# A change to a kernel

A Trainium2 kernel in raw Bass for eight cores. Each change is traced through the code before it is run; then its result is given, and at the end why.

## The inputs

From the reference program:

~~~python
kernel_name = 'mk_recurrent_d1_jaxref_4096_6a0637'
def setup_inputs(seed: int = 0):
    np.random.seed(seed)
    _w = jnp.asarray
    def _L0_attn_setup():
        import math
        import jax, jax.numpy as jnp
        import numpy as np
        B, T, E = (2, 2048, 4096)
        H, HKV = (32, 8)
        DH = E // H
        G = H // HKV
        ROPE_THETA = 500000.0
        ROPE_FACTOR = 32.0
        HI_FREQ_FACTOR = 4.0
        LO_FREQ_FACTOR = 1.0
        ORIG_CTX = 8192
        def _rope_cos_sin(t_len):
            inv_freq = 1.0 / ROPE_THETA ** (jnp.arange(0, DH, 2, dtype=jnp.float32) / DH)
            wavelen = 2.0 * math.pi / inv_freq
            cut_lo = ORIG_CTX / HI_FREQ_FACTOR
            cut_hi = ORIG_CTX / LO_FREQ_FACTOR
            inv_freq = jnp.where(wavelen > cut_hi, inv_freq / ROPE_FACTOR, inv_freq)
            smooth = (ORIG_CTX / wavelen - LO_FREQ_FACTOR) / (HI_FREQ_FACTOR - LO_FREQ_FACTOR)
            smoothed = (1.0 - smooth) * inv_freq / ROPE_FACTOR + smooth * inv_freq
            is_medium = ~(wavelen < cut_hi) & ~(wavelen > cut_lo)
            inv_freq = jnp.where(is_medium, smoothed, inv_freq)
            pos = jnp.arange(t_len, dtype=jnp.float32)
            freqs = pos[:, None] * inv_freq[None, :]
            emb = jnp.concatenate([freqs, freqs], axis=-1)
            return (jnp.cos(emb), jnp.sin(emb))
        def _rotate_half(x):
            x1, x2 = jnp.split(x, 2, axis=-1)
            return jnp.concatenate([-x2, x1], axis=-1)
        key = jax.random.key(seed)
        kx, kq, kk, kv, ko = jax.random.split(key, 5)
        w = lambda k, shape: jax.random.normal(k, shape, jnp.float32) * 0.02
        return {'x': jax.random.normal(kx, (B, T, E), jnp.float32), 'Wq': w(kq, (E, E)), 'Wk': w(kk, (HKV * DH, E)), 'Wv': w(kv, (HKV * DH, E)), 'Wo': w(ko, (E, E))}
    _L0_attn_in = _L0_attn_setup()
    def _L0_ffn_setup():
        import jax, jax.numpy as jnp
        import numpy as np
        ALPHA = 32
        R = 16
        SCALING = ALPHA / R
        key = jax.random.key(seed)
        k1, k2, k3, k4 = jax.random.split(key, 4)
        B_, S, D = (4, 2048, 4096)
        H, r, O = (8, R, 4096)
        x = jax.random.normal(k1, (B_, S, D), dtype=jnp.float32)
        A = jax.random.normal(k2, (H, r, D), dtype=jnp.float32) * 0.02
        Bm = jax.random.normal(k3, (H, O, r), dtype=jnp.float32) * 0.02
        Wr = jax.random.normal(k4, (H, D), dtype=jnp.float32) * 0.02
        br = jnp.zeros((H,), dtype=jnp.float32)
        return {'x': x, 'A': A, 'B': Bm, 'Wr': Wr, 'br': br}
    _L0_ffn_in = _L0_ffn_setup()
    _d = {
        "L0_attn_x": _L0_attn_in["x"],
        "L0_attn_Wq": _L0_attn_in["Wq"],
        "L0_attn_Wk": _L0_attn_in["Wk"],
        "L0_attn_Wv": _L0_attn_in["Wv"],
        "L0_attn_Wo": _L0_attn_in["Wo"],
        "L0_ffn_A": _L0_ffn_in["A"],
        "L0_ffn_B": _L0_ffn_in["B"],
        "L0_ffn_Wr": _L0_ffn_in["Wr"],
        "L0_ffn_br": _L0_ffn_in["br"],
    }
    _x0 = _d["L0_attn_x"]
    _d["L0_attn_x"] = jax.random.normal(jax.random.fold_in(jax.random.key(seed), 1), (8, 2048, 4096), dtype=_x0.dtype)
    del _x0
    return _d
~~~

## The kernel

This version passes the check below. Parts that the changes do not touch are left out, as marked.

~~~python
import math
import numpy as np
from contextlib import ExitStack
import concourse.bass as bass
import concourse.mybir as mybir
from concourse.bass_utils import run_bass_kernel_spmd
F32 = mybir.dt.float32
BF16 = mybir.dt.bfloat16
AF = mybir.ActivationFunctionType
ALU = mybir.AluOpType
AX = mybir.AxisListType
ISQ = 1.0 / math.sqrt(128.0)
LN_EPS = 1e-5
MASKED = -1.0e30
T, E, HKV, GQ = 2048, 4096, 8, 4
NH = HKV * GQ
NEC, TBL, TCH = E // 128, T // 128, T // 512
NSTEP = 16 * NH
LAG = 3
XS = 7
RING = 12
NPR = 7
GROUP_SLICES = (
    [[("Q", 4 * h + 1), ("K", h + 1), ("Q", 4 * h + 2), ("V", h + 1), ("Q", 4 * h + 3), ("Q", 4 * h + 4)]
     for h in range(HKV - 1)]
    + [[("Q", 29), ("Q", 30), ("Q", 31)]]
)
FIRST = 3
SLICES = [("K", 0), ("V", 0), ("A", 0)] + [s for g in GROUP_SLICES for s in g]
NSL = len(SLICES)
LAST_ROW = 50
def piece_table():
    out, base = [], FIRST * 128
    for g, slices in enumerate(GROUP_SLICES):
        chunks = 4 * len(slices)
        halves = 2 * (LAST_ROW if g == HKV - 1 else 64)
        w = [0.0]
        for i in range(halves):
            w.append(w[-1] + 1.0)
        ends = []
        for k in range(1, chunks):
            at = min(range(3, halves - 4, 4), key=lambda i: abs(w[i] / w[-1] - k / chunks))
            ends.append(max(at, ends[-1] + 4 if ends else 3))
        limit = halves - 4 - (halves - 4 - 3) % 4
        for k in range(chunks - 2, -1, -1):
            ends[k] = min(ends[k], limit)
            limit = ends[k] - 4
        ends.append(halves)
        lo = 0
        for k, hi in enumerate(ends):
            for i in range(lo, hi):
                a = round(32 * (w[i] - w[lo]) / (w[hi] - w[lo]))
                b = round(32 * (w[i + 1] - w[lo]) / (w[hi] - w[lo]))
                out.append((base + 32 * k + a, base + 32 * k + b))
            lo = hi
        for i in range(halves, 128):
            out.append((base + 32 * chunks, base + 32 * chunks))
        base += 32 * chunks
    return out
PIECES = piece_table()
ENDS = [[] for _ in range(NSTEP + LAG + 4)]
MIDDLE = {}
USED = {}
for _hs, (_a, _b) in enumerate(PIECES):
    for _m in range(_a, _b):
        if _m % 32 == 31:
            ENDS[_hs // 2].append(_m // 32)
            MIDDLE[_m // 32] = _hs % 2 == 0
        if _m % 128 >= 96 and _m % 4 == 3:
            USED[8 * (_m // 128) + (_m % 32) // 4] = _hs // 2
IN_EIGHTHS = 12
BEFORE = 28
LOADS = [[] for _ in range(NSTEP + LAG + 4)]
for _e in range(BEFORE, 8 * NSL):
    LOADS[max(USED.get(_e - RING, 0), 0)].append(_e)
def unit(s, b):
    hg, r = divmod(s, 16)
    return 24 * hg + (r if r < 8 else 8 + 2 * (r - 8)) + b
def units(s):
    return 1 if s % 16 < 8 else 2
def unit_cols(s, b):
    n = (s % 16 + 1) * 128
    return min(n - 1024 * b, 1024)
NU = 24 * NH
def pv_of(step):
    s0 = step - LAG
    if s0 < 0 or s0 >= NSTEP or s0 % 2 == 0:
        return None
    return s0 // 2
def pvs_before(step):
    return max(0, min(step - LAG, NSTEP) // 2)
def open_chunk(step):
    hs = 2 * step + 1
    if hs >= len(PIECES) or PIECES[hs][0] >= 128 * NSL:
        return None
    return PIECES[hs][0] // 32
def pv_bank(k):
    ci = open_chunk(2 * k + 1 + LAG)
    return k % 2 if ci is None else 1 - ci % 2
def chunk_name(ci):
    kind, i = SLICES[ci // 4]
    return kind, 4 * i + ci % 4
EVENTS = []
for _tc in range(4):
    EVENTS += [("K", _tc), ("Q", _tc)]
EVENTS += [chunk_name(_ci) for _ci in range(4, 4 * NSL) if chunk_name(_ci)[0] != "A"]
EVI = {n: i for i, n in enumerate(EVENTS)}
ROPED, TURNED = {}, {}
for _n in EVENTS:
    if _n[0] == "V":
        TURNED[_n] = ("d_vt%d" % (EVI[_n] % 2), 16 * (len(TURNED) // 2 + 1))
    else:
        ROPED[_n] = len(ROPED) + 1
FIRST8 = [0, 1, 2, 4, 5, 6, 3, 7]
BANK8 = [2, 3, 4, 5, 6, 7, 0, 1]
ORDER = FIRST8 + list(range(8, 4 * NEC))
POS = {n: i for i, n in enumerate(ORDER)}
WBANK = [2, 3, 4, 5, 0, 1]
def w_bank(n):
    return BANK8[POS[n]] if n < 8 else WBANK[(n - 8) % 6]
def b_bank(n):
    return BANK8[POS[n]] if n < 8 else 6 + n % 2
def gt_slot(n):
    return POS[n] % 8
RELOADS = [[] for _ in range(NSTEP + 8)]
for _tc in range(4):
    for _i in range(4):
        _s = max(i for i in range(NSTEP) if 4 * NSL - 4 + _tc in ENDS[i]) + 1 + _i if _tc < 3 else NSTEP
        RELOADS[_s].append((_tc, _i))
RELOADS[NSTEP - 4].append((4, 0))
RELOADS[NSTEP].append((5, 0))
class Sems:
    NAMES = (
        "d_con d_x0 d_x1 d_x2 d_x3 d_x4 d_x5 d_x6 d_s0 d_s1 d_s2 d_s3 d_s4 d_s5 d_s6 d_s7 d_s8 d_s9 d_s10 d_s11 "
        "d_q0a d_q0b d_cs0 d_cs1 d_cs2 d_cs3 d_bc0 d_bc1 d_o00 d_o01 d_o02 d_o03 d_o10 d_o11 d_o12 d_o13 "
        "d_o20 d_o21 d_o22 d_o23 d_lows d_vt0 d_vt1 "
        "d_tr0 d_tr1 d_tr2 d_tr3 d_tr4 d_tr5 d_tr6 d_ctx0 d_ctx1 d_low d_xT0 d_xT1 d_xT2 d_xT3 "
        "d_in0 d_in1 d_in2 d_in3 d_in4 d_in5 d_in6 "
        "d_o0 d_o1 d_o2 d_o3 d_o4 d_o5 d_o6 d_o7 "
        "v_con v_bn v_agg v_rec v_nmr s_std s_aff g_aff t_tr s_xev t_wfree "
        "t_R s_lg t_r1 v_rmx s_rex v_rrc v_rsc t_r2 v_sc8 t_ex s_scE v_lows "
        "t_proj t_q0 s_evac v_rot v_rope t_S v_mx v_nb s_exp v_sum v_rcp v_rhi v_rlo g_diag t_pv v_rb v_ctx "
        "t_B s_silu t_W v_gate g_add"
    ).split()
    def __init__(self, ctx, nc):
        self.h = {n: ctx.enter_context(nc.semaphore(n)) for n in self.NAMES}
    def __getitem__(self, name):
        return self.h[name]
def build_nc():
    nc = bass.Bass("TRN2", target_bir_lowering=False)
    dtt = nc.dram_tensor
    x_tok = dtt("x_tok", [T, E], F32, kind="ExternalInput").ap()
    xT = dtt("xT", [E, T], F32, kind="ExternalInput").ap()
    wq = dtt("wq", [NH * 128, E], F32, kind="ExternalInput").ap()
# ... lines 155 to 170 left out
    with ExitStack() as ctx:
        sb, ps = nc.sbuf_tensor, nc.psum_tensor
        S = Sems(ctx, nc)
# ... lines 174 to 178 left out
        rsw = ctx.enter_context(sb("rsw", [128, 512], BF16))
        id_b = ctx.enter_context(sb("id_b", [128, 128], BF16))
        ones = ctx.enter_context(sb("ones", [128, 128], BF16))
        mask = ctx.enter_context(sb("mask", [128, 128], BF16))
        st = ctx.enter_context(sb("st", [128, 128], F32))
        rhi = ctx.enter_context(sb("rhi", [128, 8], BF16))
        cosb, sinb, lows = wreg[:, 6144:8192], wreg[:, 8192:10240], wreg[:, 8192:10240]
        bigv = big.rearrange("p (c t) -> p c t", t=T)
        with ExitStack() as c1:
            q0w = c1.enter_context(sb("q0w", [128, E], BF16))
            wr_b = c1.enter_context(sb("wr_b", [128, NEC * 8], BF16))
            id_f = c1.enter_context(sb("id_f", [128, 128], F32))
            ee_b = c1.enter_context(sb("ee_b", [8, 128], BF16))
            br_s = c1.enter_context(sb("br_s", [8, 1], F32))
            xb = [c1.enter_context(sb("xb%d" % i, [128, 1024], BF16)) for i in range(3)]
            with ExitStack() as c1x:
                xs = [c1x.enter_context(sb("xs%d" % i, [128, 1024], F32)) for i in range(XS)]
            lg = c1.enter_context(sb("lg", [8, 512], F32))
            rex = c1.enter_context(sb("rex", [128, 64], F32))
            sc8 = c1.enter_context(sb("sc8", [8, T], BF16))
            scE = [c1.enter_context(sb("scE%d" % i, [128, 512], F32)) for i in range(2)]
            lowc = c1.enter_context(sb("lowc", [128, T], BF16))
        with ExitStack() as c2:
            v0 = c2.enter_context(sb("v0", [128, T], BF16))
# ... lines 203 to 212 left out
            _v0 = c3.enter_context(sb("v0_again", [128, T], BF16))
            gt = [c3.enter_context(sb("gt%d" % i, [128, 512], F32)) for i in range(8)]
            w2 = c3.enter_context(sb("w2", [128, E], BF16))
            xt = [c3.enter_context(sb("xt%d" % i, [128, 512], F32)) for i in range(4)]
        kk, vv = [k0, k1], [v0, v1]
        ww = [wreg[:, 0:4096], wreg[:, 4096:8192], w2[:, 0:4096]]
        with ExitStack() as p1:
            tp = [p1.enter_context(ps("tp%d" % i, [128, 1024], BF16)) for i in range(3)]
            kacc = p1.enter_context(ps("kacc", [128, 512], F32))
            qacc = p1.enter_context(ps("qacc", [128, 512], F32))
            racc = p1.enter_context(ps("racc", [128, 512], F32))
            aux0 = p1.enter_context(ps("aux0", [128, 512], F32))
            aux1 = p1.enter_context(ps("aux1", [128, 512], F32))
        with ExitStack() as p2:
            pb = [p2.enter_context(ps("pb%d" % i, [128, 512], F32)) for i in range(2)]
            psS = p2.enter_context(ps("psS", [128, 6 * 512], F32))
        with ExitStack() as p3:
            pw = [p3.enter_context(ps("pw%d" % i, [128, 512], F32)) for i in range(8)]
        SB0 = (0, 53)
        C_EPS, C_RMX, C_RSM, C_RRC = 106, 108, 112, 116
        NM, NB, SM, RS, RC, RL = 0, 12, 24, 40, 48, 56
        def ring_dst(e):
            return wreg[:, (e % RING) * 512:(e % RING) * 512 + 512]
        def ring_w(sl, c):
            o = ((8 * sl + c // 4) % RING) * 512 + (c % 4) * 128
            return wreg[:, o:o + 128]
        def xnt(c, tc):
            return big[:, c * T + tc * 512:c * T + tc * 512 + 512]
        def bc_w(n):
            eb = n // 4
            src = k0 if eb < 16 else v0
            return src[:, eb % 16 * 128:eb % 16 * 128 + 128]
        def load_eighth(e, n):
            if n >= RING:
                sl, j = divmod(n - RING, 8)
                if j == 7:
                    e.wait_ge(S["t_proj"], 4 * sl + 4)
                else:
                    e.wait_ge(S["t_wfree"], 7 * sl + j + 1)
            kind, i = SLICES[n // 8]
            e.dma_start(out=ring_dst(n), in_=wsrc[kind][128 * i:128 * i + 128, 512 * (n % 8):512 * (n % 8) + 512]
                        ).then_inc(S["d_s%d" % (n % RING)], 16)
        def load_tables(e, tc):
            c = slice(512 * tc, 512 * tc + 512)
            e.dma_start(out=cosb[:, c], in_=cos_t[:, c]).then_inc(S["d_cs%d" % tc], 16)
            e.dma_start(out=sinb[:, c], in_=sin_t[:, c]).then_inc(S["d_cs%d" % tc], 16)
        def load_wo(e, eb, part):
            e.dma_start(out=ww[eb % 3][:, 1024 * part:1024 * part + 1024],
                        in_=wo[128 * eb:128 * eb + 128, 1024 * part:1024 * part + 1024]
                        ).then_inc(S["d_o%d%d" % (eb % 3, part)], 16)
        def head_q(s):
            hg, r = divmod(s, 16)
            o = ((4 * hg + r // 4) % 6) * 512 + (r % 4) * 128
            return qr[:, o:o + 128]
        def normalised(e, g):
            tb, q = divmod(g, 4)
            if q in (0, 3):
                e.wait_ge(S["s_aff"], 2 * tb + (1 if q == 0 else 2))
            else:
                e.wait_ge(S["g_aff"], 2 * tb + q)
        def attention_over(e):
            e.wait_ge(S["t_pv"], NSTEP // 2)
            e.wait_ge(S["v_ctx"], NSTEP // 2)
            e.wait_ge(S["d_ctx0"], 16 * NSTEP // 4)
            e.wait_ge(S["d_ctx1"], 16 * NSTEP // 4)
        def run_sync(e):
# ... lines 279 to 296 left out
            for s in range(NSTEP):
# ... lines 298 to 310 left out
                if s == 448 + LAST_ROW + 1:
                    e.wait_ge(S["v_rope"], len(ROPED))
                    e.wait_ge(S["d_low"], 16)
                    e.dma_start(out=lows, in_=lowd[:, :]).then_inc(S["d_lows"], 16)
# ... lines 315 to 321 left out
        def turn_v(e, name):
            h, tc = divmod(name[1], 4)
            e.wait_ge(S["s_evac"], EVI[name] + 1)
            if h >= 2 and tc == 0:
                e.wait_ge(S["t_pv"], 32 * (h - 1))
            e.dma_start_transpose(
                out=vv[h % 2].rearrange("p (j d) -> p j d", d=128)[:, 4 * tc:4 * tc + 4, :],
                in_=raw[EVI[name] % 2][:, :]).then_inc(S[TURNED[name][0]], 16)
        def run_vector(e):
            e.memset(ones[:], 1.0)
            e.memset(st[:, C_EPS:C_EPS + 1], LN_EPS).then_inc(S["v_con"], 1)
            e.wait_ge(S["d_con"], 80)
            e.tensor_copy(id_b[:], id_f[:]).then_inc(S["v_con"], 1)
            e.tensor_copy(wr_b[:], xs[5][:, 0:NEC * 8]).then_inc(S["v_con"], 1)
            e.tensor_copy(mask[:], xs[5][:, 512:640]).then_inc(S["v_con"], 1)
            e.tensor_copy(ee_b[:], xs[5][0:8, 256:384]).then_inc(S["v_con"], 1)
            def stats(tb, q):
                g, b0 = 4 * tb + q, SB0[tb % 2]
                e.wait_ge(S["d_x%d" % (g % XS)], 16 * (g // XS + 1))
                for i in range(2):
                    o = b0 + 12 * q + 6 * i
                    ins = e.bn_stats(st[:, o:o + 6], xs[g % XS][:, 512 * i:512 * i + 512])
                if q == 3:
                    ins.then_inc(S["v_bn"], 1)
            def rope(name):
                kind, n = name
                tc = n % 4
                src = raw[EVI[name] % 2]
                cs, sn = cosb[:, 512 * tc:512 * tc + 512], sinb[:, 512 * tc:512 * tc + 512]
                if kind == "K":
                    h = n // 4
                    dst = kk[h % 2][:, 512 * tc:512 * tc + 512]
                else:
                    dst = qr[:, n % 6 * 512:n % 6 * 512 + 512]
                e.wait_ge(S["s_evac"], EVI[name] + 1)
                if EVI[name] < 8:
                    e.wait_ge(S["d_cs%d" % tc], 32)
                if ROPED[name] > 1:
                    e.wait_ge(S["v_rope"], ROPED[name] - 1)
                e.tensor_tensor(rsw[0:64, :], src[64:128, :], sn[64:128, :], ALU.mult)
                e.tensor_tensor(rsw[64:128, :], src[0:64, :], sn[0:64, :], ALU.mult)
                if kind == "K" and h >= 2:
                    e.wait_ge(S["t_S"], 96 * (h - 1))
                if kind == "Q" and n >= 6:
                    s_old = 16 * ((n - 6) // 4) + 4 * ((n - 6) % 4) + 3
                    e.wait_ge(S["t_S"], unit(s_old, units(s_old) - 1) + 1)
                e.tensor_tensor(dst, src[:], cs, ALU.mult).then_inc(S["v_rot"], 1)
                e.wait_ge(S["v_rot"], ROPED[name])
                e.tensor_tensor(dst, dst, rsw[:], ALU.add).then_inc(S["v_rope"], 1)
            for tb in range(TBL):
                b0 = SB0[tb % 2]
# ... lines 373 to 376 left out
                stats(tb, 2)
                stats(tb, 3)
                e.wait_ge(S["v_bn"], tb + 1)
                e.bn_aggr(st[:, agg:agg + 2], st[:, b0:b0 + 48]).then_inc(S["v_agg"], 1)
                e.wait_ge(S["s_std"], tb + 1)
                e.reciprocal(st[:, rstd:rstd + 1], st[:, std:std + 1]).then_inc(S["v_rec"], 1)
                e.wait_ge(S["v_rec"], tb + 1)
                e.scalar_tensor_tensor(st[:, nmr:nmr + 1], st[:, agg:agg + 1], -1.0, st[:, rstd:rstd + 1],
                                       ALU.mult, ALU.mult).then_inc(S["v_nmr"], 1)
                if i == 3 and tc >= 0:
                    rope(("K", tc))
                if i == 1 and tc >= 1:
                    rope(("Q", tc - 1))
            rope(("Q", 2))
            rope(("K", 3))
            rope(("Q", 3))
            e.wait_ge(S["s_aff"], 2 * TBL)
            e.wait_ge(S["g_aff"], 2 * TBL)
            for tc in range(4):
                e.wait_ge(S["t_r1"], tc + 1)
                e.reduce_max(st[:, C_RMX:C_RMX + 4], aux0[:, 0:32].rearrange("p (a b) -> p a b", b=8),
                             axis=AX.X, negate=True).then_inc(S["v_rmx"], 1)
                e.wait_ge(S["s_rex"], tc + 1)
                e.reciprocal(st[:, C_RRC:C_RRC + 4], st[:, C_RSM:C_RSM + 4]).then_inc(S["v_rrc"], 1)
                e.wait_ge(S["v_rrc"], tc + 1)
                for i in range(4):
                    ins = e.tensor_scalar(rex[:, 32 + 8 * i:40 + 8 * i], rex[:, 8 * i:8 * i + 8],
                                          st[:, C_RRC + i:C_RRC + i + 1], 8.0, ALU.mult, ALU.mult)
                ins.then_inc(S["v_rsc"], 1)
                e.wait_ge(S["t_r2"], tc + 1)
                e.tensor_copy(sc8[:, tc * 512:tc * 512 + 512], aux1[0:8, :]).then_inc(S["v_sc8"], 1)
            for tc in range(4):
                e.wait_ge(S["s_scE"], tc + 1)
                e.wait_ge(S["t_proj"], 8 + tc + 1)
                e.tensor_tensor(lowc[:, tc * 512:tc * 512 + 512], pb[(8 + tc) % 2][:], scE[tc % 2][:],
                                ALU.mult).then_inc(S["v_lows"], 1)
            def row_maximum(s, b):
                u, n = unit(s, b), unit_cols(s, b)
                o = u % 3 * 1024
                e.wait_ge(S["t_S"], u + 1)
                e.reduce_max(st[:, NM + u % 12:NM + u % 12 + 1], psS[:, o:o + n], axis=AX.X,
                             negate=True).then_inc(S["v_mx"], 1)
            for s in range(NSTEP + LAG + 2):
                if s < NSTEP:
                    row_maximum(s, 0)
                if pv_of(s - 1) is not None:
                    k = pv_of(s - 1)
                    e.wait_ge(S["t_pv"], k + 1)
                    if k >= 2:
                        e.wait_ge(S["d_ctx%d" % (k % 2)], 16 * (k // 2))
                    o = pb[pv_bank(k)]
                    if k:
                        e.wait_ge(S["v_ctx"], k)
                    e.tensor_copy(rbs[:], o[:, 256:512]).then_inc(S["v_rb"], 1)
                    e.wait_ge(S["v_rb"], k + 1)
                    e.tensor_tensor(cst[k % 2][:], o[:, 0:256], rbs[:], ALU.mult).then_inc(S["v_ctx"], 1)
                if 1 <= s <= NSTEP:
                    for ci in ENDS[s - 1]:
                        if chunk_name(ci)[0] != "V":
                            rope(chunk_name(ci))
                if s < NSTEP and units(s) == 2:
                    u = unit(s, 1)
                    row_maximum(s, 1)
                    e.wait_ge(S["v_mx"], u + 1)
                    e.tensor_tensor(st[:, NB + s % 12:NB + s % 12 + 1],
                                    st[:, NM + (u - 1) % 12:NM + (u - 1) % 12 + 1],
                                    st[:, NM + u % 12:NM + u % 12 + 1], ALU.min).then_inc(S["v_nb"], 1)
                if s >= 1 and (s - 1) % 2 == 1 and s - 1 < NSTEP:
                    k = (s - 1) // 2
                    u0, u1 = unit(s - 2, 0), unit(s - 1, units(s - 1) - 1)
                    rc = st[:, RC + 2 * (k % 4):RC + 2 * (k % 4) + 2]
                    e.wait_ge(S["s_exp"], u1 + 1)
                    if k >= 4:
                        e.wait_ge(S["g_diag"], k - 3)
                    sm = st[:, SM + u0 % 16:SM + u1 % 16 + 1]
                    if units(s - 1) == 2:
                        rs = st[:, RS + 2 * (k % 4):RS + 2 * (k % 4) + 2]
                        e.reduce_sum(rs, sm.rearrange("p (a b) -> p a b", b=2), axis=AX.X).then_inc(S["v_sum"], 1)
                        e.wait_ge(S["v_sum"], 4 * (k // 8) + k % 8 - 3)
                        e.reciprocal(rc, rs).then_inc(S["v_rcp"], 1)
                    else:
                        e.reciprocal(rc, sm).then_inc(S["v_rcp"], 1)
                    hi = rhi[:, 2 * (k % 4):2 * (k % 4) + 2]
                    e.wait_ge(S["v_rcp"], k + 1)
                    e.tensor_copy(hi, rc).then_inc(S["v_rhi"], 1)
                    e.wait_ge(S["v_rhi"], k + 1)
                    e.tensor_tensor(st[:, RL + 2 * (k % 4):RL + 2 * (k % 4) + 2], rc, hi, ALU.subtract
                                    ).then_inc(S["v_rlo"], 1)
            for p, n in enumerate(ORDER):
                e.wait_ge(S["t_W"], p + 1)
# ... lines 467 to 469 left out
        def run_scalar(e):
            def xevac(g):
                tb, q = divmod(g, 4)
                e.wait_ge(S["t_tr"], g + 1)
                e.copy(bigv[:, 8 * q:8 * q + 8, tb * 128:tb * 128 + 128],
                       tp[g % 3].rearrange("p (c t) -> p c t", t=128)).then_inc(S["s_xev"], 1)
            def norm(g):
                b0 = SB0[g // 4 % 2]
                if g >= 3:
                    e.wait_ge(S["t_tr"], g - 2)
                e.activation(xb[g % 3][:], xs[g % XS][:], AF.Identity, bias=st[:, b0 + 52:b0 + 53],
                             scale=st[:, b0 + 51:b0 + 52]).then_inc(S["s_aff"], 1)
            def evac(name, bank):
                i = EVI[name]
                if i >= 2:
                    old = EVENTS[i - 2]
                    if old[0] == "V":
                        e.wait_ge(S[TURNED[old][0]], TURNED[old][1])
                    else:
                        e.wait_ge(S["v_rope"], ROPED[old])
                e.activation(raw[i % 2][:], bank[:], AF.Copy, bias=0.0,
                             scale=ISQ if name[0] == "K" else 1.0).then_inc(S["s_evac"], 1)
            def evac_k0(tc):
                e.wait_ge(S["t_proj"], tc + 1)
                evac(("K", tc), kacc)
            def evac_q0(tc):
                e.wait_ge(S["t_q0"], tc + 1)
                evac(("Q", tc), qacc)
            def evac_ring(ci):
                e.wait_ge(S["t_proj"], ci + 1)
                evac(chunk_name(ci), pb[ci % 2])
            e.wait_ge(S["v_con"], 1)
            for tb in range(TBL):
                b0 = SB0[tb % 2]
                i, tc = tb % 4, tb // 4 - 1
                e.wait_ge(S["v_agg"], tb + 1)
                e.activation(st[:, b0 + 50:b0 + 51], st[:, b0 + 49:b0 + 50], AF.Sqrt,
                             bias=st[:, C_EPS:C_EPS + 1], scale=1.0).then_inc(S["s_std"], 1)
                e.wait_ge(S["v_nmr"], tb + 1)
                norm(4 * tb)
                if tb:
                    xevac(4 * tb - 1)
                norm(4 * tb + 3)
                xevac(4 * tb)
                xevac(4 * tb + 1)
                xevac(4 * tb + 2)
                if i == 2 and tc >= 0:
                    evac_k0(tc)
                if i == 0 and tc >= 1:
                    evac_q0(tc - 1)
            xevac(4 * TBL - 1)
            evac_q0(2)
            evac_k0(3)
            evac_q0(3)
            e.wait_ge(S["d_con"], 80)
            for tc in range(4):
                e.wait_ge(S["t_R"], tc + 1)
                e.activation(lg[:], racc[0:8, :], AF.Identity, bias=br_s[:, 0:1], scale=1.0).then_inc(S["s_lg"], 1)
                evac_ring(4 + tc)
                e.wait_ge(S["v_rmx"], tc + 1)
                for i in range(4):
                    ins = e.activation(rex[:, 8 * i:8 * i + 8], aux0[:, 8 * i:8 * i + 8], AF.Exp,
                                       bias=st[:, C_RMX + i:C_RMX + i + 1], scale=1.0,
                                       accum_out=st[:, C_RSM + i:C_RSM + i + 1])
                ins.then_inc(S["s_rex"], 1)
            for tc in range(4):
                e.wait_ge(S["t_ex"], tc + 1)
                if tc >= 2:
                    e.wait_ge(S["v_lows"], tc - 1)
                e.activation(scE[tc % 2][:], aux0[:], AF.Copy, bias=0.0, scale=1.0).then_inc(S["s_scE"], 1)
            e.wait_ge(S["d_low"], 16)
            for s in range(NSTEP + 2):
                if s < NSTEP:
                    hg, r = divmod(s, 16)
                    for ci in ENDS[s]:
                        if MIDDLE[ci]:
                            evac_ring(ci)
                    for b in range(units(s)):
                        u, n = unit(s, b), unit_cols(s, b)
                        if units(s) == 1:
                            e.wait_ge(S["v_mx"], u + 1)
                            bias = st[:, NM + u % 12:NM + u % 12 + 1]
                        else:
                            e.wait_ge(S["v_nb"], 8 * hg + r - 7)
                            bias = st[:, NB + s % 12:NB + s % 12 + 1]
                        if u >= NPR:
                            e.wait_ge(S["d_tr%d" % (u % NPR)], 16 * (u // NPR))
                        e.activation(pr[u % NPR][:, 0:n], psS[:, u % 3 * 1024:u % 3 * 1024 + n], AF.Exp,
                                     bias=bias, scale=1.0, accum_out=st[:, SM + u % 16:SM + u % 16 + 1]
                                     ).then_inc(S["s_exp"], 1)
                    for ci in ENDS[s]:
                        if not MIDDLE[ci]:
# ... lines 562 to 571 left out
            for p in range(8):
                n = ORDER[p]
                e.wait_ge(S["t_B"], p + 1)
                if p < 2:
                    e.wait_ge(S["t_S"], NU)
                else:
                    u = max(u for u in range(NU - NPR, NU) if u % NPR == p - 2)
# ... lines 579 to 597 left out
            for j in range(8):
                e.wait_ge(S["d_o%d" % j], 16 * NEC // 2)
        def store_context(e, k):
            hg, kh = divmod(k, 8)
            e.wait_ge(S["v_ctx"], k + 1)
            e.dma_start(out=ctxs[hg * 128:hg * 128 + 128, kh * 256:kh * 256 + 256],
                        in_=cst[k % 2][:]).then_inc(S["d_ctx%d" % (k % 2)], 16)
        def silu(e, n):
            e.activation(gt[gt_slot(n)][:], pw[b_bank(n)][:], AF.Silu, bias=0.0, scale=2.0).then_inc(S["s_silu"], 1)
        def reload(e, tc, i):
            e.wait_ge(S["t_proj"], 4 * NSL - 3 + tc)
            e.wait_ge(S["d_ctx0"], 16 * 4 * 28)
            e.wait_ge(S["d_ctx1"], 16 * 4 * 28)
            e.dma_start(out=bigv[:, 7 * i:7 * i + 7, tc * 512:tc * 512 + 512],
                        in_=ctxs[896 * i:896 * i + 896, tc * 512:tc * 512 + 512].rearrange("(c p) t -> p c t", p=128)
                        ).then_inc(S["d_in%d" % tc], 16)
        def reload_heads(e, lo, hi, t0, t1, i):
            e.wait_ge(S["t_proj"], 4 * NSL)
            e.wait_ge(S["d_ctx0"], 64 * hi)
            e.wait_ge(S["d_ctx1"], 64 * hi)
            e.dma_start(out=bigv[:, lo:hi, t0:t1],
                        in_=ctxs[128 * lo:128 * hi, t0:t1].rearrange("(c p) t -> p c t", p=128)
                        ).then_inc(S["d_in%d" % i], 16)
        def run_gpsimd(e):
            for tb in range(TBL):
                b0 = SB0[tb % 2]
                if tb < 2:
                    for i in range(4):
                        load_eighth(e, 4 * tb + i)
                if tb == 2 or tb == 3:
                    c = slice(2048 * (tb - 2), 2048 * (tb - 2) + 2048)
                    e.dma_start(out=q0w[:, c], in_=wq[0:128, c]).then_inc(S["d_q0a" if tb == 2 else "d_q0b"], 16)
                if 4 <= tb < 8:
                    load_tables(e, tb - 4)
                if 8 <= tb < 12:
                    load_eighth(e, tb)
                e.wait_ge(S["v_nmr"], tb + 1)
                for q in (1, 2):
                    g = 4 * tb + q
                    if g >= 3:
                        e.wait_ge(S["t_tr"], g - 2)
# ... lines 639 to 642 left out
            for s in range(NSTEP + LAG + 2):
                if s >= 2 and (s - 2) % 2 == 1 and s - 2 < NSTEP:
                    k = (s - 2) // 2
                    e.wait_ge(S["v_rlo"], k + 1)
                    if k >= 2:
                        e.wait_ge(S["t_pv"], k - 1)
                    for t in range(2):
                        c = 2 * (k % 4) + t
                        e.tensor_scalar(dhi[k % 2][:, 128 * t:128 * t + 128], id_b[:], st[:, RC + c:RC + c + 1], 0.0,
                                        ALU.mult, ALU.add)
                        ins = e.tensor_scalar(dlo[k % 2][:, 128 * t:128 * t + 128], id_b[:],
                                              st[:, RL + c:RL + c + 1], 0.0, ALU.mult, ALU.add)
                    ins.then_inc(S["g_diag"], 1)
                for n in LOADS[s]:
                    load_eighth(e, n)
                if s == 448 + 40:
                    e.wait_ge(S["t_S"], 96 * (HKV - 1))
                    e.wait_ge(S["t_pv"], 32 * (HKV - 1))
                    e.dma_start(out=k0[:, :], in_=bcat[:, 0:2048]).then_inc(S["d_bc0"], 16)
                    e.dma_start(out=v0[:, :], in_=bcat[:, 2048:4096]).then_inc(S["d_bc1"], 16)
                i = s - (448 + LAST_ROW + 1)
                if 0 <= i < 8:
                    if i == 0:
                        e.wait_ge(S["t_proj"], 4 * NSL)
                        e.wait_ge(S["v_rope"], len(ROPED))
                    load_wo(e, i % 2, i // 2)
            for p, n in enumerate(ORDER):
# ... lines 670 to 680 left out
        def run_tensor(e):
            def product(bank, sl, tc, c):
                if tc == 0 and c % 4 == 0:
                    n = 8 * sl + c // 4
                    e.wait_ge(S["d_s%d" % (n % RING)], 16 * (n // RING + 1))
                ins = e.matmul(bank[:], ring_w(sl, c), xnt(c, tc), start=(c == 0), stop=(c == NEC - 1))
                if c == NEC - 1:
                    ins.then_inc(S["t_proj"], 1)
                elif tc == 3 and c % 4 == 3:
                    ins.then_inc(S["t_wfree"], 1)
            def first_k(tc, c):
                if c == 0 and tc:
                    e.wait_ge(S["s_evac"], EVI[("K", tc - 1)] + 1)
                product(kacc, 0, tc, c)
            def first_q(tc, c):
                if c == 0 and tc:
                    e.wait_ge(S["s_evac"], EVI[("Q", tc - 1)] + 1)
                if tc == 0 and c % 16 == 0:
                    e.wait_ge(S["d_q0a" if c == 0 else "d_q0b"], 16)
                ins = e.matmul(qacc[:], q0w[:, c * 128:c * 128 + 128], xnt(c, tc),
                               start=(c == 0), stop=(c == NEC - 1))
                if c == NEC - 1:
                    ins.then_inc(S["t_q0"], 1)
            def ring_chunk(ci, lo, hi):
                if lo == 0:
                    if ci >= 6:
                        before = chunk_name(ci - 2)
                        if before[0] == "A":
                            e.wait_ge(S["v_lows"], before[1] + 1)
                        else:
                            e.wait_ge(S["s_evac"], EVI[before] + 1)
                for c in range(lo, hi):
                    product(pb[ci % 2], ci // 4, ci % 4, c)
            e.wait_ge(S["v_con"], 2)
            for tb in range(TBL):
                tc = tb // 4 - 1
                for q in range(4):
                    g = 4 * tb + q
                    normalised(e, g)
                    if g >= 3:
                        e.wait_ge(S["s_xev"], g - 2)
                    for i in range(8):
                        ins = e.transpose(tp[g % 3][:, i * 128:i * 128 + 128], xb[g % 3][:, i * 128:i * 128 + 128],
                                          id_b[:])
                    ins.then_inc(S["t_tr"], 1)
                    if tc >= 0:
                        m = 4 * (4 * (tb % 4) + q)
                        if m == 0:
                            e.wait_ge(S["s_xev"], 16 * (tc + 1))
                        for i in range(m, m + 4):
                            if i < 32:
                                first_k(tc, i)
                            else:
                                first_q(tc, i - 32)
            e.wait_ge(S["s_xev"], 4 * TBL)
            for c in range(NEC):
                first_k(3, c)
            for c in range(NEC):
                first_q(3, c)
            e.wait_ge(S["v_con"], 5)
            def router_back(tc):
                e.wait_ge(S["v_rsc"], tc + 1)
                for i in range(4):
                    ins = e.transpose(aux1[0:8, i * 128:i * 128 + 128], rex[:, 32 + 8 * i:40 + 8 * i], id_f[:])
                ins.then_inc(S["t_r2"], 1)
            for tc in range(4):
                if tc:
                    e.wait_ge(S["s_lg"], tc)
                for c in range(NEC):
                    ins = e.matmul(racc[0:8, :], wr_b[:, c * 8:c * 8 + 8], xnt(c, tc),
                                   start=(c == 0), stop=(c == NEC - 1))
                ins.then_inc(S["t_R"], 1)
                if tc:
                    if tc >= 2:
# ... lines 755 to 758 left out
                for i in range(4):
                    ins = e.transpose(aux0[:, 8 * i:8 * i + 8], lg[0:8, i * 128:i * 128 + 128], id_f[0:8, 0:8])
                ins.then_inc(S["t_r1"], 1)
            for tc in range(4):
                if tc == 0:
                    ring_chunk(8, 0, 16)
                    e.wait_ge(S["v_sc8"], 3)
                    router_back(3)
                    ring_chunk(8, 16, 24)
                    e.wait_ge(S["v_sc8"], 4)
                else:
                    ring_chunk(8 + tc, 0, 16)
                    e.wait_ge(S["s_scE"], tc)
                e.matmul(aux0[:], ee_b[:], sc8[:, tc * 512:tc * 512 + 512], start=True, stop=True
                         ).then_inc(S["t_ex"], 1)
                ring_chunk(8 + tc, 24 if tc == 0 else 16, 32)
            def scores(s, b):
                hg, r = divmod(s, 16)
                u, n = unit(s, b), unit_cols(s, b)
                if u >= 3:
                    e.wait_ge(S["s_exp"], u - 2)
                if b == 0:
                    e.wait_ge(S["v_rope"], max(ROPED[("Q", 4 * hg + r // 4)], ROPED[("K", 4 * (hg // 4) + r // 4)]))
                for i in range(0, n, 512):
                    w = min(512, n - i)
                    o = u % 3 * 1024 + i
                    diagonal = b == units(s) - 1 and i + w == n
                    ins = e.matmul(psS[:, o:o + w], head_q(s), kk[hg // 4 % 2][:, 1024 * b + i:1024 * b + i + w],
                                   start=True, stop=not diagonal)
                    if diagonal:
                        ins = e.matmul(psS[:, o + w - 128:o + w], id_b[:], mask[:], start=False, stop=True)
                ins.then_inc(S["t_S"], 1)
            def contexts(k):
                hg, kh = divmod(k, 8)
                s0 = 2 * k + 1
                ci = open_chunk(s0 + LAG)
                if k:
                    e.wait_ge(S["v_ctx"], k)
                last = 4 * NSL - 1 if ci is None else ci - 1
                name = chunk_name(last)
                if name[0] == "A":
                    e.wait_ge(S["v_lows"], name[1] + 1)
                else:
                    e.wait_ge(S["s_evac"], EVI[name] + 1)
                turned, count = TURNED[("V", 4 * (hg // 4) + (2 * kh + 1) // 4)]
                e.wait_ge(S[turned], count)
                for u in range(unit(s0 - 1, 0), unit(s0, units(s0) - 1) + 1):
                    e.wait_ge(S["d_tr%d" % (u % NPR)], 16 * (u // NPR + 1))
                o = pb[pv_bank(k)]
                e.wait_ge(S["g_diag"], k + 1)
                e.matmul(o[:, 256:512], ones[:], dhi[k % 2][:], start=True, stop=False)
                e.matmul(o[:, 256:512], ones[:], dlo[k % 2][:], start=False, stop=True)
                v, p = vv[hg // 4 % 2], pt[k % 2]
                for j in range(2 * kh + 2):
                    lo = 128 if j == 2 * kh + 1 else 0
                    ins = e.matmul(o[:, lo:256], v[:, j * 128:j * 128 + 128], p[:, j * 256 + lo:j * 256 + 256],
                                   start=(j == 0), stop=(j == 2 * kh + 1))
                ins.then_inc(S["t_pv"], 1)
            def pieces(hs):
                if hs >= len(PIECES):
                    return
                a, b = PIECES[hs]
                if a < b:
                    if a % 32 == 0 and pvs_before(hs // 2 + hs % 2):
                        e.wait_ge(S["v_ctx"], pvs_before(hs // 2 + hs % 2))
                    ring_chunk(a // 32, a % 32, a % 32 + b - a)
            def b_product(n):
                if n == ORDER[0]:
                    e.wait_ge(S["d_bc0"], 16)
                    e.wait_ge(S["d_bc1"], 16)
                    e.wait_ge(S["d_lows"], 16)
                tc = n % 4
                e.matmul(pw[b_bank(n)][:], bc_w(n), lows[:, tc * 512:tc * 512 + 512], start=True, stop=True
                         ).then_inc(S["t_B"], 1)
# ... lines 833 to 917 left out
def _slabs(w, n, m):
    f = np.asarray(w, np.float32).reshape(n, m, NEC, 128)
    return np.ascontiguousarray(f.transpose(0, 3, 2, 1).reshape(n * 128, NEC * m))
# ... lines 921 to 924 left out
        wq=_slabs(Wq, NH, 128), wk=_slabs(Wk, HKV, 128), wv=_slabs(Wv, HKV, 128), wo=_slabs(Wo, NEC, 128),
# ... lines 926 to 941 left out
def kernel(L0_attn_x, L0_attn_Wq, L0_attn_Wk, L0_attn_Wv, L0_attn_Wo,
           L0_ffn_A, L0_ffn_B, L0_ffn_Wr, L0_ffn_br):
    x = np.asarray(L0_attn_x, np.float32)
    in_maps = make_inputs(x, L0_attn_Wq, L0_attn_Wk, L0_attn_Wv, L0_attn_Wo,
                          L0_ffn_A, L0_ffn_B, L0_ffn_Wr, L0_ffn_br)
    nc = build_nc()
    res = run_bass_kernel_spmd(nc, in_maps, core_ids=list(range(len(in_maps))))
    out = np.stack([np.asarray(r["outT"], np.float32).T for r in res.results])
    return np.ascontiguousarray(out)
~~~

## The check

Each version is built for the chip and then run in the instruction-level simulator with its race detector on. The run must end, and the outputs must be finite and agree with the reference within bounds. A version can fail by a data race, a semaphore race, a deadlock, NaN or inf, wrong values, a read of memory that it has not written, or a refusal by the build. The simulator fills memory that was never written with NaN and refuses most reads of bytes that still belong to an earlier tile.

## Change 1, to the kernel above

~~~diff
--- before.py
+++ after.py
@@ -17,7 +17,7 @@
 NEC, TBL, TCH = E // 128, T // 128, T // 512
 NSTEP = 16 * NH
 LAG = 3
-XS = 7
+XS = 9
 RING = 12
 NPR = 7
 GROUP_SLICES = (
@@ -25,8 +25,8 @@
      for h in range(HKV - 1)]
     + [[("Q", 29), ("Q", 30), ("Q", 31)]]
 )
-FIRST = 3
-SLICES = [("K", 0), ("V", 0), ("A", 0)] + [s for g in GROUP_SLICES for s in g]
+FIRST = 4
+SLICES = [("K", 0), ("V", 0), ("A", 0), ("Q", 0)] + [s for g in GROUP_SLICES for s in g]
 NSL = len(SLICES)
 LAST_ROW = 50
 def piece_table():
@@ -69,7 +69,7 @@
         if _m % 128 >= 96 and _m % 4 == 3:
             USED[8 * (_m // 128) + (_m % 32) // 4] = _hs // 2
 IN_EIGHTHS = 12
-BEFORE = 28
+BEFORE = 36
 LOADS = [[] for _ in range(NSTEP + LAG + 4)]
 for _e in range(BEFORE, 8 * NSL):
     LOADS[max(USED.get(_e - RING, 0), 0)].append(_e)
@@ -102,7 +102,7 @@
     return kind, 4 * i + ci % 4
 EVENTS = []
 for _tc in range(4):
-    EVENTS += [("K", _tc), ("Q", _tc)]
+    EVENTS += [("K", _tc)]
 EVENTS += [chunk_name(_ci) for _ci in range(4, 4 * NSL) if chunk_name(_ci)[0] != "A"]
 EVI = {n: i for i, n in enumerate(EVENTS)}
 ROPED, TURNED = {}, {}
@@ -131,15 +131,15 @@
 RELOADS[NSTEP].append((5, 0))
 class Sems:
     NAMES = (
-        "d_con d_x0 d_x1 d_x2 d_x3 d_x4 d_x5 d_x6 d_s0 d_s1 d_s2 d_s3 d_s4 d_s5 d_s6 d_s7 d_s8 d_s9 d_s10 d_s11 "
-        "d_q0a d_q0b d_cs0 d_cs1 d_cs2 d_cs3 d_bc0 d_bc1 d_o00 d_o01 d_o02 d_o03 d_o10 d_o11 d_o12 d_o13 "
+        "d_con d_x0 d_x1 d_x2 d_x3 d_x4 d_x5 d_x6 d_x7 d_x8 d_s0 d_s1 d_s2 d_s3 d_s4 d_s5 d_s6 d_s7 d_s8 d_s9 d_s10 d_s11 "
+        "d_cs0 d_cs1 d_cs2 d_cs3 d_bc0 d_bc1 d_o00 d_o01 d_o02 d_o03 d_o10 d_o11 d_o12 d_o13 "
         "d_o20 d_o21 d_o22 d_o23 d_lows d_vt0 d_vt1 "
         "d_tr0 d_tr1 d_tr2 d_tr3 d_tr4 d_tr5 d_tr6 d_ctx0 d_ctx1 d_low d_xT0 d_xT1 d_xT2 d_xT3 "
         "d_in0 d_in1 d_in2 d_in3 d_in4 d_in5 d_in6 "
         "d_o0 d_o1 d_o2 d_o3 d_o4 d_o5 d_o6 d_o7 "
         "v_con v_bn v_agg v_rec v_nmr s_std s_aff g_aff t_tr s_xev t_wfree "
         "t_R s_lg t_r1 v_rmx s_rex v_rrc v_rsc t_r2 v_sc8 t_ex s_scE v_lows "
-        "t_proj t_q0 s_evac v_rot v_rope t_S v_mx v_nb s_exp v_sum v_rcp v_rhi v_rlo g_diag t_pv v_rb v_ctx "
+        "t_proj s_evac v_rot v_rope t_S v_mx v_nb s_exp v_sum v_rcp v_rhi v_rlo g_diag t_pv v_rb v_ctx "
         "t_B s_silu t_W v_gate g_add"
     ).split()
     def __init__(self, ctx, nc):
@@ -185,12 +185,11 @@
         cosb, sinb, lows = wreg[:, 6144:8192], wreg[:, 8192:10240], wreg[:, 8192:10240]
         bigv = big.rearrange("p (c t) -> p c t", t=T)
         with ExitStack() as c1:
-            q0w = c1.enter_context(sb("q0w", [128, E], BF16))
+            xb = [c1.enter_context(sb("xb%d" % i, [128, 1024], BF16)) for i in range(3)]
             wr_b = c1.enter_context(sb("wr_b", [128, NEC * 8], BF16))
             id_f = c1.enter_context(sb("id_f", [128, 128], F32))
             ee_b = c1.enter_context(sb("ee_b", [8, 128], BF16))
             br_s = c1.enter_context(sb("br_s", [8, 1], F32))
-            xb = [c1.enter_context(sb("xb%d" % i, [128, 1024], BF16)) for i in range(3)]
             with ExitStack() as c1x:
                 xs = [c1x.enter_context(sb("xs%d" % i, [128, 1024], F32)) for i in range(XS)]
             lg = c1.enter_context(sb("lg", [8, 512], F32))
@@ -219,7 +218,7 @@
         with ExitStack() as p1:
             tp = [p1.enter_context(ps("tp%d" % i, [128, 1024], BF16)) for i in range(3)]
             kacc = p1.enter_context(ps("kacc", [128, 512], F32))
-            qacc = p1.enter_context(ps("qacc", [128, 512], F32))
+            _free = p1.enter_context(ps("free", [128, 512], F32))
             racc = p1.enter_context(ps("racc", [128, 512], F32))
             aux0 = p1.enter_context(ps("aux0", [128, 512], F32))
             aux1 = p1.enter_context(ps("aux1", [128, 512], F32))
@@ -354,7 +353,7 @@
                 else:
                     dst = qr[:, n % 6 * 512:n % 6 * 512 + 512]
                 e.wait_ge(S["s_evac"], EVI[name] + 1)
-                if EVI[name] < 8:
+                if EVI[name] < 4:
                     e.wait_ge(S["d_cs%d" % tc], 32)
                 if ROPED[name] > 1:
                     e.wait_ge(S["v_rope"], ROPED[name] - 1)
@@ -383,13 +382,10 @@
                 e.wait_ge(S["v_rec"], tb + 1)
                 e.scalar_tensor_tensor(st[:, nmr:nmr + 1], st[:, agg:agg + 1], -1.0, st[:, rstd:rstd + 1],
                                        ALU.mult, ALU.mult).then_inc(S["v_nmr"], 1)
-                if i == 3 and tc >= 0:
-                    rope(("K", tc))
                 if i == 1 and tc >= 1:
-                    rope(("Q", tc - 1))
-            rope(("Q", 2))
+                    rope(("K", tc - 1))
+            rope(("K", 2))
             rope(("K", 3))
-            rope(("Q", 3))
             e.wait_ge(S["s_aff"], 2 * TBL)
             e.wait_ge(S["g_aff"], 2 * TBL)
             for tc in range(4):
@@ -410,6 +406,8 @@
                 e.wait_ge(S["t_proj"], 8 + tc + 1)
                 e.tensor_tensor(lowc[:, tc * 512:tc * 512 + 512], pb[(8 + tc) % 2][:], scE[tc % 2][:],
                                 ALU.mult).then_inc(S["v_lows"], 1)
+            for tc in range(4):
+                rope(("Q", tc))
             def row_maximum(s, b):
                 u, n = unit(s, b), unit_cols(s, b)
                 o = u % 3 * 1024
@@ -492,9 +490,6 @@
             def evac_k0(tc):
                 e.wait_ge(S["t_proj"], tc + 1)
                 evac(("K", tc), kacc)
-            def evac_q0(tc):
-                e.wait_ge(S["t_q0"], tc + 1)
-                evac(("Q", tc), qacc)
             def evac_ring(ci):
                 e.wait_ge(S["t_proj"], ci + 1)
                 evac(chunk_name(ci), pb[ci % 2])
@@ -509,18 +504,15 @@
                 norm(4 * tb)
                 if tb:
                     xevac(4 * tb - 1)
+                if i == 0 and tc >= 1:
+                    evac_k0(tc - 1)
                 norm(4 * tb + 3)
                 xevac(4 * tb)
                 xevac(4 * tb + 1)
                 xevac(4 * tb + 2)
-                if i == 2 and tc >= 0:
-                    evac_k0(tc)
-                if i == 0 and tc >= 1:
-                    evac_q0(tc - 1)
             xevac(4 * TBL - 1)
-            evac_q0(2)
+            evac_k0(2)
             evac_k0(3)
-            evac_q0(3)
             e.wait_ge(S["d_con"], 80)
             for tc in range(4):
                 e.wait_ge(S["t_R"], tc + 1)
@@ -537,6 +529,8 @@
                 if tc >= 2:
                     e.wait_ge(S["v_lows"], tc - 1)
                 e.activation(scE[tc % 2][:], aux0[:], AF.Copy, bias=0.0, scale=1.0).then_inc(S["s_scE"], 1)
+            for ci in range(12, 16):
+                evac_ring(ci)
             e.wait_ge(S["d_low"], 16)
             for s in range(NSTEP + 2):
                 if s < NSTEP:
@@ -624,9 +618,6 @@
                 if tb < 2:
                     for i in range(4):
                         load_eighth(e, 4 * tb + i)
-                if tb == 2 or tb == 3:
-                    c = slice(2048 * (tb - 2), 2048 * (tb - 2) + 2048)
-                    e.dma_start(out=q0w[:, c], in_=wq[0:128, c]).then_inc(S["d_q0a" if tb == 2 else "d_q0b"], 16)
                 if 4 <= tb < 8:
                     load_tables(e, tb - 4)
                 if 8 <= tb < 12:
@@ -692,15 +683,6 @@
                 if c == 0 and tc:
                     e.wait_ge(S["s_evac"], EVI[("K", tc - 1)] + 1)
                 product(kacc, 0, tc, c)
-            def first_q(tc, c):
-                if c == 0 and tc:
-                    e.wait_ge(S["s_evac"], EVI[("Q", tc - 1)] + 1)
-                if tc == 0 and c % 16 == 0:
-                    e.wait_ge(S["d_q0a" if c == 0 else "d_q0b"], 16)
-                ins = e.matmul(qacc[:], q0w[:, c * 128:c * 128 + 128], xnt(c, tc),
-                               start=(c == 0), stop=(c == NEC - 1))
-                if c == NEC - 1:
-                    ins.then_inc(S["t_q0"], 1)
             def ring_chunk(ci, lo, hi):
                 if lo == 0:
                     if ci >= 6:
@@ -724,19 +706,14 @@
                                           id_b[:])
                     ins.then_inc(S["t_tr"], 1)
                     if tc >= 0:
-                        m = 4 * (4 * (tb % 4) + q)
+                        m = 2 * (4 * (tb % 4) + q)
                         if m == 0:
                             e.wait_ge(S["s_xev"], 16 * (tc + 1))
-                        for i in range(m, m + 4):
-                            if i < 32:
-                                first_k(tc, i)
-                            else:
-                                first_q(tc, i - 32)
+                        for i in range(m, m + 2):
+                            first_k(tc, i)
             e.wait_ge(S["s_xev"], 4 * TBL)
             for c in range(NEC):
                 first_k(3, c)
-            for c in range(NEC):
-                first_q(3, c)
             e.wait_ge(S["v_con"], 5)
             def router_back(tc):
                 e.wait_ge(S["v_rsc"], tc + 1)
@@ -772,6 +749,8 @@
                 e.matmul(aux0[:], ee_b[:], sc8[:, tc * 512:tc * 512 + 512], start=True, stop=True
                          ).then_inc(S["t_ex"], 1)
                 ring_chunk(8 + tc, 24 if tc == 0 else 16, 32)
+            for ci in range(12, 16):
+                ring_chunk(ci, 0, 32)
             def scores(s, b):
                 hg, r = divmod(s, 16)
                 u, n = unit(s, b), unit_cols(s, b)
~~~

### Trace

1. The hunks, in order.
   - `XS` 7→9. `FIRST` 3→4 with `("Q", 0)` as slice 3. `BEFORE` 28→36.
   - `EVENTS` starts with K0..K3 only.
   - Semaphores: `d_x7`, `d_x8` added; `d_q0a`, `d_q0b`, `t_q0` dropped.
   - SBUF: `q0w` removed, `xb` moved to the base of `c1`. PSUM: `qacc` becomes an unused `free` bank.
   - Vector: the `d_cs` test becomes `EVI < 4`; K ropes move; Q0 ropes follow the `lowc` loop.
   - Scalar: `evac_q0` removed, `evac_k0` moved, `evac_ring(12..15)` added before the `d_low` wait.
   - GpSimd: the `q0w` loads are removed. Tensor: `first_q` removed, two K products per transpose group, `ring_chunk(12..15)` added.

2. SBUF layout of `c1`. `q0w` held 4096 bf16, 8192 B per partition. Two more `xs` buffers of 1024 F32 take 8192 B, so the peak is unchanged. The new order is `xb` at 0..6144, then `wr_b` 512, `id_f` 512, `ee_b` 256, `br_s`, and `xs` from about 7.4 K. `lg`, `rex`, `sc8`, `scE`, `lowc` (2048+256+4096+4096+4096 = 14592 B) reuse the `xs` area, well within its 36864 B.

3. `v0` is first in `c2`, 4096 B, so it now lies over `xb[0]` and `xb[1]` instead of `q0w`. Can a V0 transpose DMA land while `xb` is still used? `turn_v` waits `s_evac >= EVI+1`, and V 0 has EVI 4, so five. The fifth evacuation waits `t_proj >= 5`, which Tensor raises on chunk 4, after every transpose of `xb`. The TensorE page of the Trainium skill states that matmuls start and complete in program order. Scalar and GpSimd writes of `xb` precede those transposes through `normalised`. `wr_b`, still read by the router then, begins at 6144, outside `v0`. No overlap in time.

4. Do other `c2` buffers meet `lg`..`lowc`, which sit 8 KiB lower now? Names in that stretch are left out. The `pr` writes follow Scalar's `e.wait_ge(S["d_low"], 16)`. Stored `lowc` implies four `v_lows`, hence `s_scE` 4, `t_ex` 4, and the end of `sc8`, `ee_b`, `rex` and `id_f` reads. `dhi`/`dlo`, `cst` and `rbs` come after `s_exp`; `v1` and later K evacuations come after Scalar's wait. The Q0 ropes run before `d_low`, but write only `rsw` and `qr`. `qr` and `raw` were already written while `xs` was live, so they lie outside the reused area.

5. Event counts. K0..3 are EVI 0..3, V0..3 4..7, Q0..3 8..11. `ROPED`: K 1..4, Q 5..8. Scalar evacuates K0 at tb=8, K1 at tb=12, K2 and K3 after the loop, V in the router loop, Q last: `s_evac` 1..12 in that order. Vector ropes K0 at tb=9, K1 at tb=13, K2, K3, then Q0..3: `v_rope` 1..8. Both orders equal the tables. `TURNED` for V: d_vt0 16, d_vt1 16, d_vt0 32, d_vt1 32. Later slices add four events each, so parity holds.

6. K phase. `m = 2*(4*(tb%4)+q)` goes 0, 2, ... 30: 32 products over four blocks. K0 ends at tb=7, q=3, raising `t_proj` to 1. Could the moved `evac_k0(0)` at tb=8 deadlock? Scalar does `norm(32)`, `xevac(31)`, then waits `t_proj >= 1`. Tensor's products after g=31 need nothing later from Scalar. Tensor at tb=8 transposes g=32 (norm 32 issued), waits `s_xev` 32 (xevac 31 done), then waits `s_evac` 1. It proceeds. Vector's K0 rope at tb=9 needs only `s_evac` 1 and `d_cs0` 32, whose table loads GpSimd issues at tb=4. At the end `first_k(3,0)` needs `s_evac` 3; K2's evacuation needs `t_proj` 3 and `v_rope` 1, both earlier. K3's needs `v_rope` 2 from tb=13. That chain drains.

7. Q0 in the ring. Chunk 12 uses pb[0]; `before` is chunk 10, A 2, so `v_lows >= 3`. Chunk 13 waits for 4; chunks 14 and 15 wait `s_evac` 9 and 10. The fourth `v_lows` needs `s_scE` 4 and `t_proj` 12, all issued before. Scalar's evac of Q0 waits `d_vt0 >= 32`, of Q1 `d_vt1 >= 32`, of Q2 and Q3 `v_rope` 5 and 6, and Vector is then past the `lowc` loop. The initial `turn_v` calls are not printed; each waits only for a V evacuation (h=0 has no `t_pv` wait), so nothing shown makes them depend on Q.

8. Ring loads. Slice 3 is eighths 24..31, slots 0..7, waiting `d_s` 48 in slots 0..7. The loads of 12 up to `BEFORE` sit in left-out GpSimd lines; by the constant they would be 12..35. Load 24 waits on eighth 12 (`t_wfree` 7+4+1=12), load 35 on eighth 23 (`t_proj` 12); both come before chunk 12 finishes and need no later GpSimd work. `LOADS[0]` gets 36..43, released by slice 3's own products: `t_wfree` 22..28, `t_proj` 16 for eighth 31. 44 frees from eighth 32, in `USED`. This is the former pattern shifted by one slice. `t_wfree` remains seven per slice in tensor order.

9. Piece table. `base = 4*128`, so the first attention chunk is 16, slice 4, Q1. Bank parity is unchanged by a shift of four. `contexts` early has `ci-1 = 15`, Q3, an event with EVI. Chunk 16 waits for Q2's evacuation. `NSL` is 49, and reload thresholds use `4 * NSL`.

10. PSUM. `scores(0)` now waits `v_rope >= 5`. The Q0 rope lies after the whole `lowc` loop, which waited for `s_scE` 4, so aux0 (bank 6) has been read before u=2 writes it; aux1 was read before `v_sc8` 4. kacc (bank 3) was read before K3's rope. Each reuse is ordered.

11. Cosine tables: the K ropes wait for all four `d_cs`; Q ropes run later on Vector, so dropping the wait loses nothing. `xs[5]` still takes constants and then g=5; the `x` loads are partly unseen (run_sync), but stats indexes `d_x%d` by `g % XS` and names exist through 8.

12. Weighing: no fault survives on the printed lines. The riskiest new access is the V0 transpose DMA into `v0` over `xb`, closed by `e.wait_ge(S["s_evac"], EVI[name] + 1)`. What remains is the unseen load loops in run_sync and run_gpsimd. The forecast is that the version passes.

Verdict before the run: it passes the check (chance of passing: 87 in 100).

### Result

The version passed the check. It also gave the right result on a Trainium2 chip.

## Why change 1 passed

A near version failed with a data race:

~~~text
RaceCondition: Single-core race (core 0)
WRITE(v0) without proper synchronization with prior op READ(wr_b) which is PE instruction #709, but this WRITE is only synchronized with PE instructions through #704. The current op is SDMA packets on HWDGE queue of SP (qSPDynamicHW) engines 0,1,2,3,4,5,6,7,8,9,10,11,12,13,14,15 (#69 on engine 0).
Prior Instruction I-18378 :  PE Matmult out=[dt.float32@racc_set:[[512, 8], [1, 512]]] in=[dt.bfloat16@big_set+512:[[65536, 128], [1, 512]], dt.bfloat16@wr_b_set:[[256, 128], [1, 8]]] start_tensor_calc=True stop_tensor_calc=False tile_size=(128, 32) tile_position=(0, 0) 
[cut]
~~~

From that version to this one:

~~~diff
--- before.py
+++ after.py
@@ -186,9 +186,9 @@
         bigv = big.rearrange("p (c t) -> p c t", t=T)
         with ExitStack() as c1:
+            xb = [c1.enter_context(sb("xb%d" % i, [128, 1024], BF16)) for i in range(3)]
             wr_b = c1.enter_context(sb("wr_b", [128, NEC * 8], BF16))
             id_f = c1.enter_context(sb("id_f", [128, 128], F32))
             ee_b = c1.enter_context(sb("ee_b", [8, 128], BF16))
             br_s = c1.enter_context(sb("br_s", [8, 1], F32))
-            xb = [c1.enter_context(sb("xb%d" % i, [128, 1024], BF16)) for i in range(3)]
             with ExitStack() as c1x:
                 xs = [c1x.enter_context(sb("xs%d" % i, [128, 1024], F32)) for i in range(XS)]
~~~

`c2` reopens the space that `c1` used, and its first buffer, `v0`, takes 4096 B per partition at the base. The V0 transpose DMA writes there on `e.wait_ge(S["s_evac"], EVI[name] + 1)`. Five evacuations imply only that chunk 4 is done; `wr_b` is still needed by the router products of later `tc`.

Before the change, the 8192 B of `q0w` lay at the base and kept `wr_b` away from `v0`. The change removes `q0w`. The moved `xb` line replaces it: three buffers of 2048 B fill 0 to 6144, so `v0` covers only `xb[0]` and `xb[1]`. Every transpose that reads them comes before chunk 4 on Tensor, whose matmuls complete in program order by the TensorE page of the Trainium skill.

The near version has `wr_b` first, at 0 to 512 B, inside `v0`. Its message names that pair: the write of `v0` is ordered with PE only through #704, and #709 reads `wr_b`. The operand `big_set+512` with `start_tensor_calc=True` is the first router product of `tc` 1. Four `t_r1` transposes between chunk 4's end and that product would fit the gap. The rule comes from the message and the code: a write that reuses bytes must be ordered after their last reader.

The trace in hindsight. The forecast was right, and step 3 decided it: it placed `v0` over `xb[0]` and `xb[1]`, found `wr_b` still in use, and put it at 6144, outside `v0`; the near version reports the overlap that this placement avoids. Recounted: 14592 B, `t_wfree` 12 and 22 to 28, `t_proj` 12 and 16, `NSL` 49, `v_rope` 1 to 8. One detail of step 9 is false: the first call, `contexts(0)`, uses `open_chunk(4)`, which reads `PIECES[9]` in chunk 17, so `ci - 1` starts at 16, not 15. Chunk 16 is `("Q", 4)`, also an event, so the step's conclusion stands. Steps 4, 7, 8 and 11 rested partly on left-out lines: the buffer names in `c2`, the first `turn_v` calls, the loads from 12 up to `BEFORE`, the `x` loads. The pass settles those doubts for the simulator's check, and the chip run gave the right result.

To carry over. When a buffer is removed from the base of a region that a later scope reuses, lay out both scopes in bytes and check that the last reader of whatever slides under the later buffer is ordered before its first write.
